# A change to a kernel

A Trainium2 kernel in raw Bass. Each change is traced through the code before it is run; then its result is given, and at the end why.

## The inputs

From the reference program:

~~~python
kernel_name = 'mk_gnn_preln_d2_gnn_r8_32d1f5'
~~~

The reference program's inputs, by name, type and shape:

~~~text
x: float32 [12500, 128]
src: int32 [200000]
dst: int32 [200000]
edge_type_4: int32 [200000]
edge_weight: float32 [200000]
L0_gnn_W1: float32 [4, 128, 128]
L0_gnn_root1: float32 [128, 128]
L0_gnn_b1: float32 [128]
L0_gnn_W2: float32 [4, 128, 128]
L0_gnn_root2: float32 [128, 128]
L0_gnn_b2: float32 [128]
L1_gnn_W: float32 [128, 128]
L1_gnn_b: float32 [128]
~~~

## The kernel

This version passes the check below. Parts that the changes do not touch are left out, as marked.

~~~python
import concourse.bass as bass
from concourse import mybir
from contextlib import ExitStack
P = 128
CG = 4
UG = 4
UC = CG * UG
RING = 4
NSLOT = RING * UC
W = 48
XR = 4
BT = 7
EARLY = 6
OB = 8
SE = 4
AE = 8
LEAD = 2
SETTLED = 12
LN_EPS = 1e-5
RANGE_EPS = 1e-8
def build(nc, x, src, dst, etype, weight, W1, root1, b1, W2, root2, b2, W3, b3, out):
    fp32, bf16, i32 = mybir.dt.float32, mybir.dt.bfloat16, mybir.dt.int32
    ALU, ACT, AX = mybir.AluOpType, mybir.ActivationFunctionType, mybir.AxisListType.X
    REDUCE_MAX = bass.bass_isa.ReduceOp.max
    N, D = x.shape
    E = src.shape[0]
    R = W1.shape[0]
    RD = R * D
    NT = -(-N // P)
    last_rows = N - (NT - 1) * P
    ACC = max(NT * P, N + W)
    C = -(-E // P)
    tail_edges = E - (C - 1) * P
    NG = -(-C // CG)
    NU = -(-NG // UG)
    NI = -(-NU // RING)
    NO = NU // SE
    AO = NU // AE
    last_units = NU - (NI - 1) * RING
    last_chunks = C - (NU - 1) * UC
    CT = -(-C // P)
    MB = -(-CT // 4)
    RW = R * W
    NB = NT // BT
    RAW = RING * UG
    SK = UC - CG
    LASTQ = NG - (NU - 1) * UG - 1
    WIN = max(2 * UC * RW, 4 * CT * P)
    full = (CT - 1) * P
    rest = C - full - 1
    LIST_LOADS = (CT > 1) + (rest > 0) + 1 + (tail_edges < P)
# ... lines 52 to 54 left out
    table0 = nc.dram_tensor("table0", (N, D), fp32, kind="Internal").ap()
    table1 = nc.dram_tensor("table1", (NT * P, RD), fp32, kind="Internal").ap()
    table2 = nc.dram_tensor("table2", (NT * P, 2 * D), fp32, kind="Internal").ap()
# ... lines 58 to 61 left out
    with ctx:
        def sb(name, shape, dt=fp32):
            return ctx.enter_context(nc.sbuf_tensor(name, shape, dt))
        def sem(name):
            return ctx.enter_context(nc.semaphore(name))
        acc = sb("acc", [P, ACC])
        src_col, code_col = sb("src_col", [P, C], i32), sb("code_col", [P, C], i32)
        key_col, rel, key0 = sb("key_col", [P, C]), sb("rel", [P, C]), sb("key0", [P, C])
# ... lines 70 to 77 left out
        single_src, single_type = sb("single_src", [NO, P], i32), sb("single_type", [NO, P], i32)
# ... lines 79 to 84 left out
        window = win[:, 0:NSLOT * W].rearrange("p (s w) -> p s w", w=W)
        gwindow = win[:, 0:RD]
        lists = [win[:, a * CT * P:(a + 1) * CT * P] for a in range(4)]
        sums = sb("sums", [P, 2, UG, RW])
        x_rows = sb("x_rows", [P, XR, D])
        h_rows = sb("h_rows", [P, XR, D])
        hT = sb("hT", [P, 2, P])
        tile_T = sb("tile_T", [P, 2, P])
        st = sb("st", [P, 2, RD])
        gagg = st[:, 0, :]
        first_f = st[:, 1, 0:P]
        W1s, W2s = sb("W1s", [P, R, D]), sb("W2s", [P, R, D])
        W3s, W3T = sb("W3s", [P, D]), sb("W3T", [P, D])
        root1s, root2s = sb("root1s", [P, D]), sb("root2s", [P, D])
        b1s, b2s = sb("b1s", [P, 1]), sb("b2s", [P, 1])
        b3z, b3row = sb("b3z", [P, D]), sb("b3row", [P, D])
        ident = sb("ident", [P, P])
        zeros = sb("zeros", [P, P])
        row0 = sb("row0", [P, P])
        iota = sb("iota", [P, RD])
        eps = sb("eps", [P, 1])
        stats = sb("stats", [P, 2, BT, 6])
        mv = sb("mv", [P, 2, BT, 2])
        std, rstd, shift = (sb(n, [P, 2, BT]) for n in ("std", "rstd", "shift"))
        ext, extg = sb("ext", [P, 5]), sb("extg", [P, 5])
        extm, extb = sb("extm", [5, 1]), sb("extb", [5, P])
        wscale = sb("wscale", [P, 1])
        small = sb("small", [1, 4])
        flag = sb("flag", [1, 1], i32)
        gtmp = sb("gtmp", [P, 6])
        bank = [ctx.enter_context(nc.psum_tensor(f"bank{k}", [P, 512], fp32)) for k in range(8)]
        list_ps, first_ps, base_ps, w3_ps, ext_ps, extg_ps = bank[4:8], bank[3], bank[0], bank[5], bank[6], bank[7]
        half_ps, mix_ps, wide_ps, own0_ps, turn_ps = bank[0:4], bank[4], bank[5], bank[6], bank[7]
        own_ps = turn_ps[:, P:2 * P]
        agg_ps, fin_ps, end_ps = bank[0:4], bank[4:6], bank[7]
        HC = UC // 2
        iota_ps = bank[6][:, 0:W]
        match_ps = bank[6][:, 64:64 + HC * W].rearrange("p (c w) -> p c w", w=W)
        s_first, s_first_f, s_first_t = sem("s_first"), sem("s_first_f"), sem("s_first_t")
        s_list = [sem(f"s_list{k}") for k in range(4)]
        s_weights = sem("s_weights")
        s_const, s_const_d = sem("s_const"), sem("s_const_d")
        s_cast_a, s_cast_d = sem("s_cast_a"), sem("s_cast_d")
        s_turned = sem("s_turned")
        s_copied_d, s_copied_a = sem("s_copied_d"), sem("s_copied_a")
        s_base, s_base_c = sem("s_base"), sem("s_base_c")
        s_ext, s_ext_t, s_ext_b, s_extg = sem("s_ext"), sem("s_ext_t"), sem("s_ext_b"), sem("s_extg")
        s_flag = sem("s_flag")
        s_w3, s_w3c = sem("s_w3"), sem("s_w3c")
        s_clear = sem("s_clear")
        s_step = sem("s_step")
        s_hold = sem("s_hold")
        s_idx, s_eq, s_window = sem("s_idx"), sem("s_eq"), sem("s_window")
        s_row = [[sem(f"s_row{g}_{k}") for k in range(CG - 1)] for g in range(RING * UG)]
        s_tail = [sem(f"s_tail{k}") for k in range(last_chunks)]
        s_agg, s_acc = sem("s_agg"), sem("s_acc")
        s_begun = sem("s_begun")
        s_single = [[sem(f"s_single{r}{b}") for b in range(2)] for r in range(3)]
        s_single_at = sem("s_single_at")
        s_single_list = sem("s_single_list")
        s_by_act = [sem(f"s_by_act{b}") for b in range(2)]
        s_idx_part, s_agg_part = sem("s_idx_part"), sem("s_agg_part")
        s_stats, s_mv, s_std, s_rstd, s_shift, s_norm, s_tab = (
            sem(n) for n in ("s_stats", "s_mv", "s_std", "s_rstd", "s_shift", "s_norm", "s_tab"))
        s_wide, s_half, s_sums, s_mix = (sem(n) for n in ("s_wide", "s_half", "s_sums", "s_mix"))
        s_hturn, s_hT, s_own0, s_own0_add = (sem(n) for n in ("s_hturn", "s_hT", "s_own0", "s_own0_add"))
        s_prep, s_fin, s_fin_a, s_fin_d = (sem(n) for n in ("s_prep", "s_fin", "s_fin_a", "s_fin_d"))
        s_own, s_own_sb, s_zero = sem("s_own"), sem("s_own_sb"), sem("s_zero")
        s_load = [sem(f"s_load{k}") for k in range(2)]
        s_hload = [sem(f"s_hload{k}") for k in range(2)]
        s_x, s_tabled = [sem(f"s_x{b}") for b in range(NB)], [sem("s_tabled_a"), sem("s_tabled_b")]
        s_stored = [sem("s_stored0"), sem("s_stored1")]
        s_gidx, s_grow = sem("s_gidx"), sem("s_grow")
        s_gs, s_gwindow, s_gagg, s_gagg_sb, s_gmix, s_gacc = (
            sem(n) for n in ("s_gs", "s_gwindow", "s_gagg", "s_gagg_sb", "s_gmix", "s_gacc"))
        def wait(eng, s, v):
            if isinstance(v, int) and v <= 0:
                return
            eng.wait_ge(s, v)
        def hold(eng, at=None):
            if not isinstance(at, int):
                eng.sem_inc(s_hold)
        def first(b, n):
            return isinstance(b, int) and b < n
        def units(unit, first_unit=0):
            for u in range(first_unit, NU):
                unit(u // RING, u % RING)
        def fours(eng, tile):
            for v in range(XR):
                tile(v, v, 0)
            with eng.Fori(1, NT // XR) as i:
                for v in range(XR):
                    tile(i * XR + v, v, i)
            for v in range(NT % XR):
                tile(NT // XR * XR + v, v, NT // XR)
        def groups_of(u):
            return range(UG) if not isinstance(u, int) else range(min(UG, NG - u * UG))
        def chunks_of(u):
            return UC if not isinstance(u, int) else min(UC, C - u * UC)
        def group_chunks(u, q):
            return CG if not isinstance(u, int) else min(CG, C - (u * UG + q) * CG)
        def columns(t, n=1):
            return acc[:, bass.ds(t * P, n * P)]
        def rows_signal(u, k):
            return s_tail[k] if u == NU - 1 else s_row[u % RING * UG + k // CG][min(k % CG, CG - 2)]
        def by_sp(r, u):
            return u % SE == SE - 1 and (r > 0 or u >= SE)
        def is_single(r, u, k=SK):
            return k == SK and (by_sp(r, u) or by_act(r, u))
        def by_act(r, u):
            return r > 0 and u % AE == 1 and AE < u < AO * AE
        def act_number(r, u):
            return (r - 1) * (AO - 1) + u // AE - 1
        def single_number(r, j):
            return r * NO + j - 1
        def single_buffer(n):
            return spare[:, n % 2, :]
        def single_gathers(r, u):
            units_so_far = [(p, w) for p in range(r + 1) for w in range(u % RING, NU - 1 if p < r else u + 1, RING)]
            return 16 * sum(not is_single(p, w) for p, w in units_so_far)
# ... lines 205 to 221 left out
        def chunk_rows(r, u, k):
            if is_single(r, u, k) and by_act(r, u):
                return spare_a[:, act_number(r, u) % 2, :]
            if is_single(r, u, k):
                return single_buffer(single_number(r, u // SE))
            return rows[:, u % RING * UC + k, :]
        def paced(r, u, k):
            return k % CG == 1 and (r > 0 or u >= SETTLED)
        def pairs_of(s):
            return len(range(s, NT // 2, 2))
        def stored_by(r, s, n):
            return 16 * ((0, NT // 2, NT // 2 + pairs_of(s))[r] + n)
        def loaded_by(t, n):
            return 16 * (n + 1 + (isinstance(t, int) and t >= NT - 2))
        def x_loads(s):
            return 16 * (pairs_of(s) + ((NT // 2 - 1) % 2 == s))
        def fin_of(t, s):
            return end_ps if isinstance(t, int) and t == NT - 1 else fin_ps[s]
        def inner_of(t, s):
            return hT[:, 0, :] if isinstance(t, int) and t == NT - 1 else tile_T[:, s, :]
        def wide_row_of(t, s):
            if isinstance(t, int) and t == NT - 1:
                return sums[:, 0, :, :].rearrange("p g w -> p (g w)")[:, 0:RD]
            return st[:, s, :]
        def agg_of(u, v, q):
            return agg_ps[v + 1] if u == NU - 1 and q == LASTQ else agg_ps[v]
        def wide_of(t):
            return half_ps[t - (NT - 2)] if isinstance(t, int) and t >= NT - 2 else wide_ps
        def block(b):
            return acc[:, b * BT * P:(b + 1) * BT * P].rearrange("p (t d) -> p t d", d=D)
        def block_parts(b):
            if b < NB - 1:
                return [(0, BT, P)]
            return [(0, BT - 1, P), (BT - 1, BT, last_rows)]
        ZB = EARLY
        TURNS = (1, 2, 0, 3)
        TABLED = [16 * sum(len(block_parts(b)) for b in bs) for bs in (range(ZB), range(ZB, NB))]
        def x_blocks(b):
            return 16 * len(block_parts(b))
# ... lines 261 to 265 left out
            def load_block(b):
                for lo, hi, n in block_parts(b):
                    eng.dma_start(block(b)[0:n, lo:hi, :],
                                  x[(b * BT + lo) * P:(b * BT + hi - 1) * P + n, :].rearrange("(t p) d -> p t d", p=n)
                                  ).then_inc(s_x[b], 16)
# ... lines 271 to 286 left out
            def tile_rows(t):
                return last_rows if t == NT - 1 else P
            def load_pair(to, fr, t, signal):
                s = t % XR
                if t < NT - 2:
                    eng.dma_start(to[:, s:s + 2, :], fr[t * P:(t + 2) * P, :].rearrange("(a p) d -> p a d", p=P)
                                  ).then_inc(signal[s // 2], 16)
                else:
                    for k in range(2):
                        n = tile_rows(t + k)
                        eng.dma_start(to[0:n, s + k, :], fr[(t + k) * P:(t + k) * P + n, :]).then_inc(signal[s // 2], 16)
# ... lines 298 to 324 left out
            def table1_out(t):
                eng.wait_ge(s_fin_a, t + 1)
                eng.dma_start(table1[t * P:(t + 1) * P, :], wide_row_of(t, t % 2)).then_inc(s_stored[t % 2], 16)
            def next_h(t):
                eng.wait_ge(s_hturn, t + 1)
                load_pair(h_rows, table0, t - 1 + XR, s_hload)
            def next_x(t):
                eng.wait_ge(s_own, t + 1)
                load_pair(x_rows, x, t - 1 + XR, s_load)
            def table2_out(t):
                s = t // 2 % 2
                eng.wait_ge(s_fin_a, t + (NT + 2))
                eng.wait_ge(s_fin_d, t + 2)
                eng.dma_start(table2[t * P:(t + 2) * P, :].rearrange("(a p) d -> p a d", p=P),
                              st[:, s, :].rearrange("p (a d) -> p a d", a=2)).then_inc(s_stored[s], 16)
            def load_x2(t):
                s = t % XR
                eng.dma_start(x_rows[:, s:s + 2, :], table2[t * P:(t + 2) * P, D:2 * D].rearrange("(a p) d -> p a d", p=P)
                              ).then_inc(s_load[s // 2], 16)
            def first_x2():
                table_stored(2)
                eng.wait_ge(s_own, NT)
                for t in range(0, XR, 2):
                    load_x2(t)
            def table_stored(r):
                for s in range(2):
                    eng.wait_ge(s_stored[s], stored_by(r, s, 0))
# ... lines 352 to 386 left out
            def singles(r, u):
                if u < 2:
                    if r > 0:
                        single_rows(r, 0, u * P // 2, (u + 1) * P // 2)
                else:
                    j, part = divmod(u + 2, SE)
                    if 0 < j < NO:
                        single_rows(r, j, part * P // SE, (part + 1) * P // SE)
# ... lines 395 to 421 left out
        def _(eng):
# ... lines 423 to 430 left out
            def gather(table, slot, signal):
                eng.indirect_dma_start(
                    out=rows[:, slot, :], out_offset=None, in_=table[:, :],
                    in_offset=bass.IndirectOffsetOnAxis(ap=idx[:, slot:slot + 1], axis=0)).then_inc(signal, 16)
            def gather_unit(table, r, i, v):
                u = i * RING + v
# ... lines 437 to 452 left out
            def table_ready(r):
                if r == 0:
                    for k in range(2):
                        eng.wait_ge(s_tabled[k], TABLED[k])
                else:
                    for s in ((1, 0) if r == 1 else (0, 1)):
                        eng.wait_ge(s_stored[s], stored_by(r, s, 0))
            def fast(r):
                table_ready(r)
                units(lambda i, v: gather_unit(gathered[r], r, i, v), first_unit=0 if r else RING)
            def general(r):
                table_ready(r)
                with eng.Fori(0, C) as c:
                    eng.wait_ge(s_gidx, c + (r * C + 1))
                    hold(eng)
                    gather(gathered[r], 0, s_grow)
# ... lines 469 to 479 left out
        def _(eng):
            def root_of_var(e, p, n):
                eng.wait_ge(s_mv, e + 1)
                eng.activation(std[:, p, 0:n], mv[:, p, 0:n, 1], ACT.Sqrt, bias=eps[:, 0:1]).then_inc(s_std, 1)
            def normalise(out_rows, in_rows, p, k):
                n = out_rows.shape[0]
                return eng.activation(out_rows, in_rows, ACT.Relu, bias=shift[0:n, p, k:k + 1], scale=rstd[0:n, p, k:k + 1])
            def table_rows(b, last):
                if b < last:
                    root_of_var(b + 1, (b + 1) % 2, BT)
                eng.wait_ge(s_shift, b + 1)
                for lo, hi, n in block_parts(b):
                    for t in range(lo, hi):
                        a = block(b)[0:n, t, :]
                        ins = normalise(a, a, b % 2, t)
                ins.then_inc(s_tab, 1)
            eng.wait_ge(s_const_d, N_CONST_D)
            root_of_var(0, 0, BT)
# ... lines 498 to 501 left out
            part = lists[0][0:C - full, full:full + P]
            eng.activation(part, part.bitcast(i32), ACT.Copy).then_inc(s_cast_a, 1)
            table_rows(EARLY - 1, EARLY - 1)
            def copy_lists(a):
                for t in range(MB):
                    n = TURNS.index(a) * MB + t
                    w = min(512, C - t * 512)
                    eng.wait_ge(s_turned, n + 1)
                    eng.activation((type_col if a == 0 else w_col)[:, t * 512:t * 512 + w], list_ps[n % 4][:, 0:w],
                                   ACT.Copy).then_inc(s_copied_a, 1)
            copy_lists(0)
            copy_lists(3)
# ... lines 514 to 516 left out
            def clear_early():
                eng.wait_ge(s_tabled[0], TABLED[0])
                eng.memzero(acc[:, 0:ZB * BT * P]).then_inc(s_zero, 1)
            eng.wait_ge(s_weights, 16 * N_WEIGHTS)
            eng.wait_ge(s_flag, 1)
            narrow = eng.value_load(flag[0:1, 0:1], min_val=0, max_val=1)
            def own_turned(t, s):
                eng.wait_ge(s_hturn, t + 1)
                eng.activation(hT[:, s, :], turn_ps[:, 0:P], ACT.Copy).then_inc(s_hT, 1)
            def prep(r, t, s):
                if not isinstance(t, int):
                    wait(eng, s_fin, t + (r * NT - 1))
                hold(eng, t)
                if r == 0:
                    eng.activation(inner_of(t, s), columns(t), ACT.Relu, bias=b1s[:, 0:1]).then_inc(s_prep, 1)
                else:
                    eng.activation(tile_T[:, s, :], columns(t), ACT.Copy).then_inc(s_prep, 1)
            def wide_out(t, s, n):
                if not isinstance(t, int) or t < NT - 1:
                    wait(eng, s_stored[s], n * 16)
                eng.wait_ge(s_fin, t + 1)
                eng.activation(wide_row_of(t, s), wide_of(t)[:, :], ACT.Copy).then_inc(s_fin_a, 1)
            def own_out(t):
                eng.wait_ge(s_own, t + 1)
                hold(eng, t)
                eng.activation(columns(t), own_ps, ACT.Identity, bias=b2s[:, 0:1]).then_inc(s_own_sb, 1)
            def finish0(t, s, n):
                if not isinstance(t, int):
                    wide_out(t, s, n)
                    own_out(t)
                    return
                own_out(t)
                if t < NT - 1:
                    wait(eng, s_stored[s], n * 16)
                eng.activation(wide_row_of(t, s), wide_of(t)[:, :], ACT.Copy).then_inc(s_fin_a, 1)
            def finish1(t, v, n, events):
                s = v % 2
                root_of_var(t + events, s, 1)
                eng.wait_ge(s_shift, t + (events + 1))
                if not isinstance(t, int):
                    eng.wait_ge(s_stored[v // 2], n * 16 + stored_by(1, 0, 0))
                normalise(st[:, v // 2, s * 2 * D:s * 2 * D + D], fin_of(t, s)[:, 0:D], s, 0).then_inc(s_fin_a, 1)
            def finish1_last(events):
                t = NT - 2
                h = t // 2 % 2
                root_of_var(t + events, 0, 2)
                eng.wait_ge(s_shift, t + (events + 1))
                for k in range(2):
                    normalise(st[:, h, k * 2 * D:k * 2 * D + D], fin_of(t + k, k)[:, 0:D], 0, k).then_inc(s_fin_a, 1)
            def first_round():
                def sums_out(u, v, h, w):
                    eng.wait_ge(s_half, u * 2 + (h + 1))
                    eng.activation(sums[:, v % 2, 2 * h:2 * h + w, :].rearrange("p g w -> p (g w)"),
                                   half_ps[v % 2 * 2 + h][:, 0:w * RW], ACT.Copy).then_inc(s_sums, 1)
                def unit(i, v):
                    u = i * RING + v
                    for q in range(UG):
                        n = group_chunks(u, q) if first(u, RING) else 0
                        g, p = u * UG + q, q % 2
                        if n:
                            root_of_var(NB + g, p, n)
                        if q == 0 and not first(u, 3):
                            finish0(u - 3, (v - 3) % 2, i * 2 + (v - 3) // 2)
                        if q < 2 and not first(u, 1):
                            sums_out(u - 1, v - 1, q, 2)
                        if q == 2 and u != 0:
                            own_turned(u, v % 2)
                        if n:
                            eng.wait_ge(s_shift, NB + g + 1)
                            for k in range(n):
                                slot = rows[:, v * UC + q * CG + k, :]
                                ins = normalise(slot, slot, p, k)
                            ins.then_inc(s_norm, 1)
                        if q == UG - 1 and u == 0:
                            own_turned(u, v % 2)
                        if q == 2 and u == 1:
                            clear_early()
                        if q == UG - 1 and not first(u, 2):
                            eng.wait_ge(s_acc, u * UG)
                            prep(0, u - 2, v % 2)
# ... lines 597 to 605 left out
                for t in range(NT - 3, NT):
                    own_out(t)
            def act_rows(r, u):
                j, part = divmod(u + AE - 1, AE)
                if not 0 < j < AO:
                    return
                n = act_number(r, j * AE + 1)
                if part == 0:
                    if j == 1:
                        eng.wait_ge(s_single_at, 7)
                        for s in range(2):
                            eng.wait_ge(s_stored[s], stored_by(r, s, 0))
                    if n > 1:
                        r0, j0 = divmod(n - 2, AO - 1)
                        eng.wait_ge(s_agg, r0 * NU + (j0 + 1) * AE + 2)
                table = in_bytes[r]
                for p in range(part * P // AE, (part + 1) * P // AE, OB):
                    found = nc.values_load_multi_w_load_instructions(
                        act_at[r - 1][j:j + 1, p:p + OB], engines=(mybir.EngineType.Activation,), min_val=0,
                        max_val=table.shape[1] - row_bytes,
                        skip_runtime_bounds_check_because="the lists name nodes of the graph alone")[1]
                    for k in range(OB):
                        eng.dma_start(spare_a[p + k:p + k + 1, n % 2, :].bitcast(mybir.dt.uint8),
                                      table[0:1, bass.ds(found[k], row_bytes)]).then_inc(s_by_act[n % 2], 16)
            def fast(r):
                def unit(i, v):
                    u = i * RING + v
                    if r == 1 and not first(u, 2):
                        finish1(u - 2, (u - 2) % XR, (u - 2) // XR, NB + RAW)
                    if not first(u, 1):
                        eng.wait_ge(s_acc, u * UG + (r * NG + UG) if not isinstance(u, int) else r * NG + min(u * UG + UG, NG))
                        prep(r, u - 1, (v - 1) % 2)
                    act_rows(r, u)
                units(unit)
                prep(r, NT - 1, (NT - 1) % 2)
                if r == 1:
                    finish1_last(NB + RAW)
            def general(r):
                if r == 0:
                    clear_early()
                    with eng.Fori(0, C) as c:
                        with eng.Fori(0, NT) as v:
                            event = c * NT + v + 1
                            eng.wait_ge(s_gagg, event)
                            eng.activation(gagg, agg_ps[0][:, :], ACT.Copy).then_inc(s_gagg_sb, 1)
                eng.wait_ge(s_gacc, (r + 1) * C * NT)
                def tile(t, v, i):
                    s = v % 2
                    if r == 0:
                        own_turned(t, s)
                        eng.wait_ge(s_own0_add, t + 1)
                    prep(r, t, s)
                    if r == 0:
                        finish0(t, s, i * 2 + v // 2)
                    elif r == 1:
                        finish1(t, v, i, NB)
                fours(eng, tile)
            with eng.If(narrow == 1):
# ... lines 664 to 670 left out
        def _(eng):
# ... lines 672 to 674 left out
            def copied(n):
                a, t = TURNS[n // MB], n % MB
                return (s_copied_a, t + 1 + (MB if a == 3 else 0)) if a in (0, 3) else (s_copied_d, (a - 1) * MB + t + 1)
            cast = ((s_cast_a, 1), (s_cast_d, 1), (s_cast_d, 2), (s_list[3], 16 * LIST_LOADS))
            for n in range(4 * MB):
# ... lines 680 to 688 left out
                for t in range(4 * t4, min(4 * t4 + 4, CT)):
                    k = min(P, C - t * P)
                    ins = eng.transpose(list_ps[n % 4][:, (t % 4) * P:(t % 4) * P + k], lists[a][0:k, t * P:(t + 1) * P],
                                        ident[0:k, 0:k])
                ins.then_inc(s_turned, 1)
            eng.wait_ge(s_copied_a, 2 * MB)
            eng.wait_ge(s_ext, 1)
# ... lines 696 to 705 left out
            def mix(rhs, w):
                for k in range(R):
                    ins = eng.matmul(mix_ps[:, 0:w], W1s[:, k, :], rhs(k), start=(k == 0), stop=(k == R - 1))
                return ins
            def own_turn(i, t, slot):
                eng.wait_ge(s_hload[slot // 2], loaded_by(t, i))
                if not isinstance(t, int):
                    wait(eng, s_own_sb, t - 2)
                eng.transpose(turn_ps[:, 0:P], h_rows[:, slot, :], ident[:, :]).then_inc(s_hturn, 1)
            def own0(t, s):
                eng.wait_ge(s_hT, t + 1)
                if not isinstance(t, int) or t == NT - 1:
                    wait(eng, s_own0_add, t)
                eng.matmul(own0_ps[:, 0:P], root1s[:, :], hT[:, s, :], start=True, stop=True).then_inc(s_own0, 1)
            def wide_in(t, s):
                eng.wait_ge(s_prep, t + 1)
                if not isinstance(t, int):
                    wait(eng, s_fin_a, t)
                eng.matmul(wide_of(t)[:, :], inner_of(t, s), W2s[:, :, :].rearrange("p r d -> p (r d)"),
                           start=True, stop=True).then_inc(s_fin, 1)
            def own_in(t, s, x_slot):
                if isinstance(t, int):
                    eng.wait_ge(s_load[x_slot // 2], loaded_by(t, t // XR))
                wait(eng, s_own_sb, t)
                eng.matmul(own_ps, root2s[:, :], inner_of(t, s), start=True, stop=False)
                eng.matmul(own_ps, x_rows[:, x_slot, :], ident[:, :], start=False, stop=True).then_inc(s_own, 1)
            def finish0(t, s, x_slot):
                wide_in(t, s)
                own_in(t, s, x_slot)
            def finish(r, t, s):
                eng.wait_ge(s_prep, t + (r * NT + 1))
                if r == 1 and first(t, 2):
                    eng.wait_ge(s_fin_a, NT)
                    eng.wait_ge(s_acc, NG)
                elif first(t, 2):
                    eng.wait_ge(s_fin_a, 2 * NT)
                    wait(eng, s_fin_d, t + (NT - 1))
                elif not isinstance(t, int):
                    if r == 1:
                        eng.wait_ge(s_fin_a, t + (NT - 1))
                    eng.wait_ge(s_fin_d, t + ((r - 1) * NT - 1))
                if r == 1:
                    eng.transpose(fin_of(t, s)[:, 0:D], tile_T[:, s, :], ident[:, :]).then_inc(s_fin, 1)
                else:
                    eng.matmul(fin_of(t, s)[:, 0:D], tile_T[:, s, :], W3T[:, :], start=True, stop=True).then_inc(s_fin, 1)
            def first_round():
                def mix_unit(u, v, w):
                    eng.wait_ge(s_sums, u * 2 + 2)
                    mix(lambda k: sums[:, v % 2, 0:w, k * W:(k + 1) * W], w * W).then_inc(s_mix, 1)
                def unit(i, v):
                    u = i * RING + v
                    for q in range(UG):
                        h = q // 2
                        if q in groups_of(u):
                            n = group_chunks(u, q)
                            g = u * UG + q
                            raw = first(u, RING)
                            for k in range(n):
                                if not raw:
                                    wait_rows(eng, 0, u, q * CG + k)
                                if k == 0 and (raw or g == RING * UG):
                                    eng.wait_ge(s_wide, g + 1)
                                    if q % 2 == 0:
                                        wait(eng, s_sums, u * 2 + (h - 3))
                                    if raw:
                                        eng.wait_ge(s_norm, g + 1)
                                if k == CG - 1 and not raw and g < NG - 1:
                                    eng.wait_ge(s_wide, g + 2)
                                ins = eng.matmul(half_ps[v % 2 * 2 + h][:, q % 2 * RW:(q % 2 + 1) * RW], chunk_rows(0, u, q * CG + k),
                                                 wide[:, v % 2, q * CG + k, :], start=(k == 0), stop=(k == n - 1))
                                if k == 0:
                                    ins.then_inc(s_begun, 1)
                            if q % 2 == 1 or q == groups_of(u)[-1]:
                                ins.then_inc(s_half, 1)
                        if q == (0 if u == NU - 1 else 1) and not first(u, 1):
                            mix_unit(u - 1, v - 1, UG)
                            own_turn(i, u, v)
                        if q == 1 and u == NU - 1:
                            own0(u, v % 2)
                    if u == 0:
                        own_turn(i, u, v)
                    if u < NU - 1:
                        own0(u, v % 2)
                        if not first(u, 2):
                            finish0(u - 2, v % 2, (v - 2) % XR)
# ... lines 791 to 796 left out
            def fast(r):
                def unit(i, v):
                    u = i * RING + v
                    if u < RING:
                        if r > 1:
                            eng.wait_ge(s_acc, r * NG)
                        eng.wait_ge(s_window, u * 2 + ((r - 1) * 2 * NU + 2))
                    for q in groups_of(u):
                        n = group_chunks(u, q)
                        if u == NU - 1 and q == LASTQ:
                            eng.wait_ge(s_acc, r * NG + (u - 2) * UG)
                        for k in range(n):
                            slot = v * UC + q * CG + k
                            wait_rows(eng, r, u, q * CG + k)
                            if k == CG - 1 and q == UG - 1 and RING - 1 <= u < NU - 1:
                                eng.wait_ge(s_window, u * 2 + ((r - 1) * 2 * NU + 4))
                            ins = eng.matmul(agg_of(u, v, q)[:, q * W:(q + 1) * W], chunk_rows(r, u, q * CG + k), window[:, slot, :],
                                             start=(k == 0), stop=(k == n - 1))
                            if k == 0:
                                ins.then_inc(s_begun, 1)
                        if q == groups_of(u)[-1]:
                            ins.then_inc(s_agg, 1)
                        if u == NU - 1 and q == LASTQ - 1:
                            ins.then_inc(s_agg_part, 1)
                        if q == 1 and not first(u, 2):
                            finish(r, u - 2, v % 2)
                if r == 1:
                    eng.wait_ge(s_sums, 2 * NU)
                    eng.wait_ge(s_fin_a, NT)
                units(unit)
                for t in range(NT - 2, NT):
                    finish(r, t, t % 2)
            def general(r):
                with eng.Fori(0, C) as c:
                    eng.wait_ge(s_grow, c * 16 + (r * C * 16 + 16))
                    hold(eng)
                    with eng.Fori(0, NT) as v:
                        event = c * NT + v + (r * C * NT + 1)
                        eng.wait_ge(s_gwindow, event)
                        if r == 0:
                            eng.matmul(agg_ps[0][:, :], rows[:, 0, :], gwindow, start=True, stop=True).then_inc(s_gagg, 1)
                            eng.wait_ge(s_gagg_sb, event)
                            mix(lambda k: gagg[:, k * P:(k + 1) * P], P).then_inc(s_gmix, 1)
                        else:
                            eng.matmul(mix_ps[:, 0:P], rows[:, 0, :], gwindow[:, 0:P], start=True, stop=True).then_inc(s_gmix, 1)
                def tile(t, v, i):
                    if r == 0:
                        own_turn(i, t, v)
                        own0(t, v % 2)
                        finish0(t, v % 2, v)
                    else:
                        finish(r, t, v % 2)
# ... lines 849 to 861 left out
        def _(eng):
            steps = [0]
            def link(ins):
                steps[0] += 1
                ins.then_inc(s_step, 1)
                eng.wait_ge(s_step, steps[0])
# ... lines 868 to 877 left out
            def mean_and_var(e, p, sources):
                hold(eng, e)
                for k, rows_k in enumerate(sources):
                    ins = eng.bn_stats(stats[0:rows_k.shape[0], p, k, :], rows_k)
                ins.then_inc(s_stats, 1)
                eng.wait_ge(s_stats, e + 1)
                hold(eng, e)
                for k, rows_k in enumerate(sources):
                    n = rows_k.shape[0]
                    ins = eng.bn_aggr(mv[0:n, p, k, :], stats[0:n, p, k, :])
                ins.then_inc(s_mv, 1)
            def scale_and_shift(e, p, n):
                eng.wait_ge(s_std, e + 1)
                eng.reciprocal(rstd[:, p, 0:n], std[:, p, 0:n]).then_inc(s_rstd, 1)
                eng.wait_ge(s_rstd, e + 1)
                eng.scalar_tensor_tensor(out=shift[:, p, 0:n], in0=mv[:, p, 0:n, 0], scalar=-1.0, in1=rstd[:, p, 0:n],
                                         op0=ALU.mult, op1=ALU.mult).then_inc(s_shift, 1)
            def table_stats(b):
                eng.wait_ge(s_x[b], x_blocks(b))
                mean_and_var(b, b % 2, [block(b)[0:n, t, :] for lo, hi, n in block_parts(b) for t in range(lo, hi)])
# ... lines 898 to 965 left out
            def clear_rest():
                eng.wait_ge(s_tabled[1], TABLED[1])
                eng.memset(acc[:, ZB * BT * P:ACC], 0.0).then_inc(s_zero, 1)
            eng.wait_ge(s_single_list, 64)
            eng.tensor_scalar(single_at[0][:, :], single_src[:, :], float(row_bytes), None, ALU.mult).then_inc(s_single_at, 1)
            eng.tensor_scalar(single_at[2][:, :], single_src[:, :], float(2 * row_bytes), None, ALU.mult).then_inc(s_single_at, 1)
            eng.tensor_scalar(single_at[1][:, :], single_type[:, :], float(row_bytes), None, ALU.mult).then_inc(s_single_at, 1)
            eng.tensor_scalar(act_at[1][:, :], act_src[:, :], float(2 * row_bytes), None, ALU.mult).then_inc(s_single_at, 1)
            eng.tensor_scalar(act_at[0][:, :], act_type[:, :], float(row_bytes), None, ALU.mult).then_inc(s_single_at, 1)
            eng.wait_ge(s_single_at, 5)
            eng.scalar_tensor_tensor(out=act_at[0][:, :], in0=act_src[:, :], scalar=float(R * row_bytes),
                                     in1=act_at[0][:, :], op0=ALU.mult, op1=ALU.add).then_inc(s_single_at, 1)
            eng.scalar_tensor_tensor(out=single_at[1][:, :], in0=single_src[:, :], scalar=float(R * row_bytes),
                                     in1=single_at[1][:, :], op0=ALU.mult, op1=ALU.add).then_inc(s_single_at, 1)
            eng.wait_ge(s_flag, 1)
            narrow = eng.value_load(flag[0:1, 0:1], min_val=0, max_val=1)
            def codes():
                link(eng.scalar_tensor_tensor(out=code_col[:, :], in0=src_col[:, :], scalar=float(R), in1=type_col[:, :],
                                              op0=ALU.mult, op1=ALU.add))
            def bases(u, n):
                return nc.values_load_multi_w_load_instructions(
                    base_i[0:1, bass.ds(u * UG, n)], engines=(mybir.EngineType.DVE,), min_val=0, max_val=N - 1,
                    skip_runtime_bounds_check_because="the lists name nodes of the graph alone")[1]
            def add(r, g, base, sums_ps):
                a = acc[:, bass.ds(base, W)]
                if r > 0 or g % UG or g < RING * UG:
                    wait(eng, s_acc, g + r * NG)
                eng.tensor_tensor(a, a, sums_ps, ALU.add).then_inc(s_acc, 1)
            def add_own0(t):
                a = columns(t)
                if not isinstance(t, int) or t == NT - 1:
                    eng.wait_ge(s_own0, t + 1)
                eng.tensor_tensor(a, a, own0_ps[:, 0:P], ALU.add).then_inc(s_own0_add, 1)
            def finish1(t, v, n, events):
                s = v % 2
                eng.wait_ge(s_fin, t + (NT + 1))
                mean_and_var(t + events, s, [fin_of(t, s)[:, 0:D]])
                eng.wait_ge(s_stored[v // 2], n * 16 + stored_by(1, 0, 0))
                eng.tensor_tensor(st[:, v // 2, s * 2 * D + D:s * 2 * D + 2 * D], fin_of(t, s)[:, 0:D], b3row[:, :], ALU.add).then_inc(s_fin_d, 1)
                eng.tensor_copy(columns(t), zeros[:, :]).then_inc(s_zero, 1)
                scale_and_shift(t + events, s, 1)
            def finish1_last(events):
                t = NT - 2
                h = t // 2 % 2
                eng.wait_ge(s_fin, t + (NT + 2))
                mean_and_var(t + events, 0, [fin_of(t + k, k)[:, 0:D] for k in range(2)])
                eng.wait_ge(s_stored[h], t // XR * 16 + stored_by(1, 0, 0))
                for k in range(2):
                    eng.tensor_tensor(st[:, h, k * 2 * D + D:k * 2 * D + 2 * D], fin_of(t + k, k)[:, 0:D], b3row[:, :],
                                      ALU.add).then_inc(s_fin_d, 1)
                scale_and_shift(t + events, 0, 2)
                for k in range(2):
                    eng.tensor_copy(columns(t + k), zeros[:, :]).then_inc(s_zero, 1)
            def stored_out(t):
                h = t % XR // 2
                eng.wait_ge(s_stored[h], t // XR * 16 + stored_by(2, h, 0))
            def loaded_x2(t):
                h = t % XR // 2
                eng.wait_ge(s_load[h], t // XR * 16 + (x_loads(h) + 16))
            def finish2(t, v, n):
                h, s = v // 2, v % 2
                eng.wait_ge(s_fin, t + (2 * NT + 1))
                if not isinstance(t, int):
                    eng.wait_ge(s_stored[h], n * 16 + stored_by(2, h, 0))
                    eng.wait_ge(s_load[h], n * 16 + (x_loads(h) + 16))
                eng.tensor_tensor(st[:, h, s * D:(s + 1) * D], fin_of(t, s)[:, 0:D], x_rows[:, v, :], ALU.add).then_inc(s_fin_d, 1)
            def sums_ready(r):
                if r == 1:
                    eng.wait_ge(s_own_sb, NT)
                elif r == 2:
                    eng.wait_ge(s_zero, NT + 2)
            def table_rows(to, fr, r):
                if r == 2:
                    return eng.tensor_scalar(to, fr, 2.0, None, ALU.mult)
                return eng.tensor_copy(to, fr)
            def take_idx(c, v, n, r=0):
                to, of = idx[:, v * UC:v * UC + n], src_col[:, c:c + n]
                if r == 1:
                    eng.scalar_tensor_tensor(out=to, in0=of, scalar=float(R), in1=type_col[:, c:c + n],
                                             op0=ALU.mult, op1=ALU.add).then_inc(s_idx, 1)
                else:
                    table_rows(to, of, r).then_inc(s_idx, 1)
            def half_idx(u, h, signal):
                eng.wait_ge(s_half, u * 2 + h + 1)
                lo, c = u * UC + h * HC, (u + RING) * UC + h * HC
                eng.tensor_copy(idx[:, lo:lo + HC], src_col[:, c:c + HC]).then_inc(signal, 1)
            def first_round():
                def adds(u, v, w):
                    base = bases(u, w)
                    if u == NU - 1:
                        add_own0(u)
                    if first(u, 1):
                        clear_rest()
                        eng.wait_ge(s_zero, 2)
                    eng.wait_ge(s_mix, u + 1)
                    if first(u, RING) or u == NU - 1:
                        wait(eng, s_own0_add, u + (u == NU - 1))
                        wait(eng, s_acc, u * UG)
                    for q in range(w):
                        add(0, u * UG + q, base[q], mix_ps[:, q * W:(q + 1) * W])
                def unit(i, v):
                    u = i * RING + v
                    for q in range(UG):
                        n = group_chunks(u, q) if q in groups_of(u) else 0
                        g, p = u * UG + q, q % 2
                        raw = n if first(u, RING) else 0
                        if raw:
                            for k in range(n):
                                wait_rows(eng, 0, u, q * CG + k)
                            mean_and_var(NB + g, p, [rows[:, v * UC + q * CG + k, :] for k in range(n)])
                        if n:
                            if q == 0 and not first(u, 2):
                                eng.wait_ge(s_half, u * 2 - 2)
                            if q == 1 and not first(u, RING):
                                eng.wait_ge(s_own0_add, u - 1)
                            if q == 2 and not first(u, 1):
                                eng.wait_ge(s_own0, u)
                            if q == 3 and not first(u, 1):
                                eng.wait_ge(s_acc, u * UG)
                                add_own0(u - 1)
                            for k in range(n):
                                c = u * UC + (q * CG + k)
                                ins = eng.tensor_scalar(wide[:, v % 2, q * CG + k, :], iota[:, 0:RW], key0[:, bass.ds(c, 1)],
                                                        sw_col[:, bass.ds(c, 1)], ALU.is_equal, ALU.mult)
                            ins.then_inc(s_wide, 1)
                            if raw:
                                scale_and_shift(NB + g, p, n)
                        if q == 0 and 1 <= u <= RING:
                            half_idx(u - 1, 1, s_idx)
                        if q == UG - 1 and u < RING:
                            half_idx(u, 0, s_idx_part)
                        if q == 1 and u > RING and u + RING - 1 < NU:
                            eng.wait_ge(s_half, u * 2)
                            take_idx(u * UC + (RING - 1) * UC, (v - 1) % RING, chunks_of(u + RING - 1))
                        if q == 2 and not first(u, 1):
                            adds(u - 1, v - 1, UG)
                        if q == 3 and not n:
                            eng.wait_ge(s_acc, u * UG)
                            add_own0(u - 1)
                units(unit)
                adds(NU - 1, NU - 1, NG - (NU - 1) * UG)
            def fast(r):
                wt = sw_col if r < 2 else w_col
                def weigh(c, v, h, n, u):
                    lo, n = h * HC, min(HC, n - h * HC)
                    slots = window[:, v * UC + lo:v * UC + lo + n, :]
                    part = u * 2 + ((r - 1) * 2 * NU + h + 1)
                    wait(eng, s_window, part - 1)
                    eng.tensor_tensor(match_ps[:, 0:n, :], iota_ps.unsqueeze(1).to_broadcast([P, n, W]),
                                      rel[:, bass.ds(c + lo, n)].unsqueeze(2).to_broadcast([P, n, W]),
                                      ALU.is_equal).then_inc(s_eq, 1)
                    eng.wait_ge(s_eq, part)
                    eng.tensor_tensor(slots, match_ps[:, 0:n, :],
                                      wt[:, bass.ds(c + lo, n)].unsqueeze(2).to_broadcast([P, n, W]),
                                      ALU.mult).then_inc(s_window, 1)
                if r == 1:
                    eng.wait_ge(s_half, 2 * NU)
                    eng.wait_ge(s_own0_add, NT)
                    link(eng.tensor_copy(iota_ps, iota[:, 0:W]))
                for u in range(RING):
                    take_idx(u * UC, u, UC, r)
                for u in range(RING):
                    for h in range(2):
                        weigh(u * UC, u, h, UC, u)
                sums_ready(r)
                def unit(i, v):
                    u = i * RING + v
                    ahead = not isinstance(u, int) or u + RING < NU
                    n = chunks_of(u + RING) if ahead else 0
                    c = u * UC + RING * UC
                    if r == 2 and u > 1 and u % 2 == 0:
                        stored_out(u - 2)
                    elif r == 2 and u > 0:
                        loaded_x2(u - 1)
                    base = bases(u, len(groups_of(u)))
                    if not first(u, 2):
                        finish(u - 2, (u - 2) % XR, (u - 2) // XR)
                    if u < NU - 1:
                        eng.wait_ge(s_agg, u + ((r - 1) * NU + 1))
                    else:
                        eng.wait_ge(s_agg_part, r)
                    if ahead:
                        take_idx(c, v, n, r)
                    for q in groups_of(u):
                        if u == NU - 1 and q == LASTQ:
                            eng.wait_ge(s_agg, r * NU)
                        add(r, u * UG + q, base[q], agg_of(u, v, q)[:, q * W:(q + 1) * W])
                        if ahead and q % 2 == 1:
                            weigh(c, v, q // 2, n, u + RING)
                def finish(t, v, n):
                    if r == 1:
                        finish1(t, v, n, NB + RAW)
                    else:
                        finish2(t, v, n)
                units(unit)
                if r == 1:
                    finish1_last(NB + RAW)
                else:
                    stored_out(NT - 2)
                    for t in range(NT - 2, NT):
                        finish2(t, t % XR, t // XR)
            def general(r):
                code, weights = ((src_col, sw_col), (code_col, sw_col), (src_col, w_col))[r]
                if r == 0:
                    codes()
                    eng.wait_ge(s_clear, 1)
                    clear_rest()
                    eng.wait_ge(s_zero, 2)
                sums_ready(r)
                pre, per = 3, 8 if r == 0 else 2
                with eng.Fori(0, C) as c:
                    start, at, wt, ty, ok, key = (gtmp[:, k:k + 1] for k in range(6))
                    done = c * (NT * per + pre) + (0, C * (NT * 8 + 3), C * (NT * 10 + 6))[r]
                    table_rows(idx[:, 0:1], code[:, bass.ds(c, 1)], r).then_inc(s_gidx, 1)
                    eng.memset(start, 0.0).then_inc(s_gs, 1)
                    eng.tensor_copy(wt, weights[:, bass.ds(c, 1)]).then_inc(s_gs, 1)
                    eng.tensor_scalar(ty, type_col[:, bass.ds(c, 1)], float(P), 1.0, ALU.mult, ALU.add).then_inc(s_gs, 1)
                    with eng.Fori(0, NT) as v:
                        event = c * NT + v + (r * C * NT + 1)
                        so_far = done + v * per + pre
                        eng.wait_ge(s_gs, so_far)
                        eng.tensor_tensor(at, key_col[:, bass.ds(c, 1)], start, ALU.subtract).then_inc(s_gs, 1)
                        if r == 0:
                            eng.wait_ge(s_gs, so_far + 1)
                            eng.tensor_scalar(ok, at, 0.0, None, ALU.is_ge).then_inc(s_gs, 1)
                            eng.tensor_scalar(key, at, float(P), None, ALU.is_lt).then_inc(s_gs, 1)
                            eng.wait_ge(s_gs, so_far + 3)
                            eng.tensor_tensor(ok, ok, key, ALU.mult).then_inc(s_gs, 1)
                            eng.tensor_tensor(at, at, ty, ALU.add).then_inc(s_gs, 1)
                            eng.wait_ge(s_gs, so_far + 5)
                            eng.tensor_tensor(at, at, ok, ALU.mult).then_inc(s_gs, 1)
                            eng.wait_ge(s_gs, so_far + 6)
                            eng.tensor_scalar(at, at, -1.0, None, ALU.add).then_inc(s_gs, 1)
                        eng.wait_ge(s_gs, so_far + (per - 1))
                        width = RD if r == 0 else P
                        eng.tensor_scalar(gwindow[:, 0:width], iota[:, 0:width], at, wt,
                                          ALU.is_equal, ALU.mult).then_inc(s_gwindow, 1)
                        eng.tensor_scalar(start, start, float(P), None, ALU.add).then_inc(s_gs, 1)
                        a = columns(v)
                        eng.wait_ge(s_gmix, event)
                        eng.tensor_tensor(a, a, mix_ps[:, 0:P], ALU.add).then_inc(s_gacc, 1)
                        eng.wait_ge(s_gacc, event)
                def tile(t, v, i):
                    if r == 0:
                        add_own0(t)
                    elif r == 1:
                        finish1(t, v, i, NB)
                    else:
                        finish2(t, v, i)
# ... lines 1215 to 1222 left out
N_CONST_D = 3
N_WEIGHTS = 8
_INS = ['x', 'src', 'dst', 'edge_type_4', 'edge_weight', 'L0_gnn_W1', 'L0_gnn_root1', 'L0_gnn_b1', 'L0_gnn_W2',
        'L0_gnn_root2', 'L0_gnn_b2', 'L1_gnn_W', 'L1_gnn_b']
def kernel(**inputs):
# ... lines 1228 to 1233 left out
    for name in _INS:
        a = _np.ascontiguousarray(inputs[name])
        arrays[f"in_{name}_dram"] = a
        args.append(nc.dram_tensor(f"in_{name}_dram", a.shape, _mybir.dt.from_np(a.dtype), kind="ExternalInput").ap())
    x = inputs['x']
    args.append(nc.dram_tensor("out_0_dram", tuple(x.shape), _mybir.dt.float32, kind="ExternalOutput").ap())
# ... lines 1240 to 1243 left out
~~~

## The check

Each version is built for the chip and then run in the instruction-level simulator with its race detector on. The run must end, and the outputs must be finite and agree with the reference within bounds. A version can fail by a data race, a semaphore race, a deadlock, NaN or inf, wrong values, a read of memory that it has not written, or a refusal by the build. The simulator fills memory that was never written with NaN and refuses most reads of bytes that still belong to an earlier tile.

## Change 1, to the kernel above

~~~diff
--- before.py
+++ after.py
@@ -106,6 +106,7 @@
         stats = sb("stats", [P, 2, BT, 6])
         mv = sb("mv", [P, 2, BT, 2])
         std, rstd, shift = (sb(n, [P, 2, BT]) for n in ("std", "rstd", "shift"))
+        side_v, side_a = sb("side_v", [P, 32]), sb("side_a", [P, 32])
         ext, extg = sb("ext", [P, 5]), sb("extg", [P, 5])
         extm, extb = sb("extm", [5, 1]), sb("extb", [5, P])
         wscale = sb("wscale", [P, 1])
@@ -157,6 +158,7 @@
         s_gidx, s_grow = sem("s_gidx"), sem("s_grow")
         s_gs, s_gwindow, s_gagg, s_gagg_sb, s_gmix, s_gacc = (
             sem(n) for n in ("s_gs", "s_gwindow", "s_gagg", "s_gagg_sb", "s_gmix", "s_gacc"))
+        s_side_v, s_side_a = s_gagg, s_gagg_sb
         def wait(eng, s, v):
             if isinstance(v, int) and v <= 0:
                 return
@@ -627,6 +629,16 @@
                     for k in range(OB):
                         eng.dma_start(spare_a[p + k:p + k + 1, n % 2, :].bitcast(mybir.dt.uint8),
                                       table[0:1, bass.ds(found[k], row_bytes)]).then_inc(s_by_act[n % 2], 16)
+            def columns_by_list(u):
+                j = u % NO
+                wait(eng, s_side_a, u)
+                for p in range(0, 32, 16):
+                    at = nc.values_load_multi_w_load_instructions(
+                        single_type[j:j + 1, p:p + 16], engines=(mybir.EngineType.Activation,), min_val=0, max_val=R - 1,
+                        skip_runtime_bounds_check_because="the lists name relations alone")[1]
+                    for k in range(16):
+                        ins = eng.activation(side_a[:, p + k:p + k + 1], key0[:, bass.ds(at[k], 1)], ACT.Copy)
+                ins.then_inc(s_side_a, 1)
             def fast(r):
                 def unit(i, v):
                     u = i * RING + v
@@ -636,6 +648,8 @@
                         eng.wait_ge(s_acc, u * UG + (r * NG + UG) if not isinstance(u, int) else r * NG + min(u * UG + UG, NG))
                         prep(r, u - 1, (v - 1) % 2)
                     act_rows(r, u)
+                    if r == 2:
+                        columns_by_list(u)
                 units(unit)
                 prep(r, NT - 1, (NT - 1) % 2)
                 if r == 1:
@@ -1104,6 +1118,16 @@
                             add_own0(u - 1)
                 units(unit)
                 adds(NU - 1, NU - 1, NG - (NU - 1) * UG)
+            def columns_by_list(u):
+                j = u % NO
+                wait(eng, s_side_v, u)
+                for p in range(0, 32, 16):
+                    at = nc.values_load_multi_w_load_instructions(
+                        single_type[j:j + 1, p:p + 16], engines=(mybir.EngineType.DVE,), min_val=0, max_val=R - 1,
+                        skip_runtime_bounds_check_because="the lists name relations alone")[1]
+                    for k in range(16):
+                        ins = eng.tensor_scalar(side_v[:, p + k:p + k + 1], key0[:, bass.ds(at[k], 1)], 1.0, None, ALU.mult)
+                ins.then_inc(s_side_v, 1)
             def fast(r):
                 wt = sw_col if r < 2 else w_col
                 def weigh(c, v, h, n, u):
@@ -1152,6 +1176,8 @@
                         add(r, u * UG + q, base[q], agg_of(u, v, q)[:, q * W:(q + 1) * W])
                         if ahead and q % 2 == 1:
                             weigh(c, v, q // 2, n, u + RING)
+                    if r == 2:
+                        columns_by_list(u)
                 def finish(t, v, n):
                     if r == 1:
                         finish1(t, v, n, NB + RAW)
~~~

### Trace

1. The diff by hunk.
- Allocation: `side_v`, `side_a`, each `[P, 32]` fp32, 128 bytes per partition.
- Names: `s_side_v, s_side_a = s_gagg, s_gagg_sb`, two existing semaphores under second names.
- ScalarE: a helper reads `single_type` into registers, 16 at a time, and copies `key0` columns to `side_a`.
- ScalarE `fast`: the helper runs at the end of each unit when `r == 2`.
- VectorE: the same helper with `tensor_scalar` into `side_v`.
- VectorE `fast`: the helper runs after the adds and weighs of each unit when `r == 2`.

2. Shapes. `block_parts` needs NT as a multiple of 7, and one tile is finished per unit, so NU = NT. `W2s` viewed as r·d fills a 512-column bank, so R = 4 and RD = 512. N = 8000 with E = 128000 fits these conditions (deduced): NT = 63, NB = 9, C = 1000, NG = 250, NU = 63, NO = 15, AO = 7. The following steps use these values.

3. Space. The large items per partition are `acc` 32256 bytes, `rows` 64·512 = 32768, `win` max(6144, 4096)·4 = 24576, about eight C-wide columns at 4000 each, `sums` 6144, `st` 4096, the weights and `iota` about 9 KB, and the row buffers about 6 KB. The sum is near 150 KB against about 208 KB usable. Growth of 256 bytes is small.

4. Is the semaphore alias dangerous? The increments of `s_gagg` are in the PE's `general`: `eng.matmul(agg_ps[0]...).then_inc(s_gagg, 1)` when `r == 0`. Its wait is ScalarE's `eng.wait_ge(s_gagg, event)` in `general(0)`. `s_gagg_sb` is incremented there and awaited by PE in `general(0)`. The new uses lie in `fast(2)`. Every engine with a fast and a general path selects with the same `flag`, through `with eng.If(narrow == 1)`; the lines that follow are left out, but the general path starts from `clear_early()` and `clear_rest()`, which `first_round` also performs, so the two paths are alternatives. On the fast path both semaphores stand at 0 when round 2 begins. Nothing printed on that path increments or awaits them otherwise.

5. Counts on VectorE. Unit 0: `wait(eng, s_side_v, 0)` returns without a wait, 32 instructions follow, and the last increments to 1. Unit 1 waits for 1. Unit 30 waits for 30. Unit 62 waits for 62 and leaves 63. Only VectorE increments it, so exactly one increment meets each threshold. Could it hang? Each wait is on an increment attached to an instruction issued earlier on the same queue, so it is always met. ScalarE has the same counts on `s_side_a`.

6. Are the repeated writes of `side_v` ordered? Unit u writes the same 32 columns as unit u−1. Within a unit the columns are distinct: p = 0 gives 0..15, p = 16 gives 16..31. The increment is on column 31's instruction alone. The Trainium skill, in its PSUM page, states that ScalarE and VectorE queues are strict FIFO and that an increment attached to an engine instruction fires at completion. The last completion therefore stands for the 31 before it. The wait comes before the first rewrite. No other engine touches either buffer, and the two engines have separate buffers.

7. Who wrote `single_type` before the VectorE load? VectorE ran `eng.wait_ge(s_single_list, 64)` before `tensor_scalar(single_at[1][:, :], single_type[:, :], ...)`, which reads the whole `[NO, P]` tensor. All rows are therefore written. j = u % 15 runs 0..14, then repeats; unit 62 gives j = 2. Columns 0:16 and 16:32 are within P = 128. It is allocated by its own `sb` call and no printed line writes it after the DMA.

8. Who orders it for ScalarE? ScalarE has no printed wait on `s_single_list`. In round 1, `act_rows(1, 1)`: divmod(1 + 7, 8) = (1, 0), 0 < 1 < 7, and part == 0 with j == 1 runs `eng.wait_ge(s_single_at, 7)`. All seven increments are by VectorE after its wait for 64. Two of them follow the wait for 5, and reaching 7 requires every one. That wait precedes every instruction of `fast(2)` on the queue, so unit 0 of round 2 is covered too.

9. Are the indices legal? `single_type` holds relation numbers: multiplied by `row_bytes` and added to src·R·`row_bytes` it forms a byte address in a row of relations. Values are 0..3, matching `max_val=R - 1`, and `key0[:, bass.ds(at[k], 1)]` stays inside C = 1000 columns. If the 1.0 scaling or dtype mattered: the value is loaded from an i32 tensor, as `base_i` and `act_at` are.

10. Is `key0` ready and stable? Round 0's VectorE reads `key0[:, bass.ds(c, 1)]` for c from 0 on all partitions to build `wide`. Its writer is in lines left out, but columns 0..3 were consumed in unit 0. For ScalarE, the chain is that read, `s_wide`, a PE matmul, `s_half`, then ScalarE's wait in `sums_out`. The write of `key0` comes before all of this. No later printed line writes `key0`, so both engines only read it in round 2.

11. Operands. ScalarE: `activation` Copy, SBUF fp32 `[P,1]` in and out. VectorE: `tensor_scalar` with one SBUF input and an fp32 immediate. Partition start is 0 and addresses are 4-byte multiples. Two engines reading one SBUF column is no conflict. VectorE has a single SBUF input, so the quadrant hang does not arise. Copy is a filler present in every table set.

12. Registers. Sixteen values live at once is more than the 8 of `act_rows` (`OB = 8`) and the 4 of `bases`. On VectorE `base` is dead by then, since the adds precede the helper; on ScalarE `found` is dead after the DMAs. The Trainium skill does not say how many registers an engine has. Nothing printed puts 16 above the limit; this remains a small risk of a build refusal.

13. Neighbours. On VectorE the helper comes after the unit's adds and weighs; it only delays the next `stored_out` or `loaded_x2`. On ScalarE it follows `act_rows` and delays `prep` of the next unit, which needs `s_acc` from VectorE; VectorE's helper waits on nothing from ScalarE. In unit 0 of round 2, PE, GpSimd and SP depend on the old increments only. No new cross-engine edge exists, so no cycle forms. Outputs never read `side_v` or `side_a`, so values are unchanged.

14. Weighing. No certain or possible fault was found. The riskiest new access is ScalarE's load from `single_type`, closed by `eng.wait_ge(s_single_at, 7)` in round 1. The remaining doubt is the live register count and the unseen branch lines. The forecast is that the version passes.

Verdict before the run: it passes the check (chance of passing: 87 in 100).

### Result

The version passed the check. It also gave the right result on a Trainium2 chip.

## Why change 1 passed

A near version failed with a data race:

~~~text
RaceCondition: Single-core race (core 0)
WRITE(acc) without proper synchronization with prior op READ(acc) which is DVE instruction #4104, but this WRITE is only synchronized with DVE instructions through #4091.
Prior Instruction I-100883 : DVE TensorScalarPtr out=[dt.float32@side_v_set+11:[[32, 128], [1, 1]]] in=[dt.float32@acc_set:R[DVE_tmp_100886][[12548, 128], [1, 1]], 1] op0=AluOpType.mult reverse0=False op1=AluOpType.bypass reverse1=False apply_transpose=False is_tensor_scalar_addr=False is_scalar_tensor_tensor=False is_tensor_tensor_scan=False negate_second_output=False 
[cut]
~~~

From that version to this one:

~~~diff
--- before.py
+++ after.py
@@ -159,4 +159,5 @@
         s_gs, s_gwindow, s_gagg, s_gagg_sb, s_gmix, s_gacc = (
             sem(n) for n in ("s_gs", "s_gwindow", "s_gagg", "s_gagg_sb", "s_gmix", "s_gacc"))
+        s_side_v, s_side_a = s_gagg, s_gagg_sb
         def wait(eng, s, v):
             if isinstance(v, int) and v <= 0:
@@ -631,10 +632,12 @@
             def columns_by_list(u):
                 j = u % NO
+                wait(eng, s_side_a, u)
                 for p in range(0, 32, 16):
                     at = nc.values_load_multi_w_load_instructions(
-                        single_src[j:j + 1, p:p + 16], engines=(mybir.EngineType.Activation,), min_val=0, max_val=N - 1,
-                        skip_runtime_bounds_check_because="the lists name nodes of the graph alone")[1]
+                        single_type[j:j + 1, p:p + 16], engines=(mybir.EngineType.Activation,), min_val=0, max_val=R - 1,
+                        skip_runtime_bounds_check_because="the lists name relations alone")[1]
                     for k in range(16):
-                        eng.activation(side_a[:, p + k:p + k + 1], acc[:, bass.ds(at[k], 1)], ACT.Copy)
+                        ins = eng.activation(side_a[:, p + k:p + k + 1], key0[:, bass.ds(at[k], 1)], ACT.Copy)
+                ins.then_inc(s_side_a, 1)
             def fast(r):
                 def unit(i, v):
@@ -1118,10 +1121,12 @@
             def columns_by_list(u):
                 j = u % NO
+                wait(eng, s_side_v, u)
                 for p in range(0, 32, 16):
                     at = nc.values_load_multi_w_load_instructions(
-                        single_src[j:j + 1, p:p + 16], engines=(mybir.EngineType.DVE,), min_val=0, max_val=N - 1,
-                        skip_runtime_bounds_check_because="the lists name nodes of the graph alone")[1]
+                        single_type[j:j + 1, p:p + 16], engines=(mybir.EngineType.DVE,), min_val=0, max_val=R - 1,
+                        skip_runtime_bounds_check_because="the lists name relations alone")[1]
                     for k in range(16):
-                        eng.tensor_scalar(side_v[:, p + k:p + k + 1], acc[:, bass.ds(at[k], 1)], 1.0, None, ALU.mult)
+                        ins = eng.tensor_scalar(side_v[:, p + k:p + k + 1], key0[:, bass.ds(at[k], 1)], 1.0, None, ALU.mult)
+                ins.then_inc(s_side_v, 1)
             def fast(r):
                 wt = sw_col if r < 2 else w_col
~~~

The easiest place to break is the DVE queue itself: each added read must be ordered against later writes of its source, and each unit rewrites the same 32 columns of `side_v`.

The near version shows the first half. Its helper read `acc[:, bass.ds(at[k], 1)]`. The message gives a DVE read of `acc` as #4104, and a later write of `acc` synchronized with DVE only through #4091. The writer is not named. It is likely the next unit's first `eng.tensor_tensor(a, a, sums_ps, ALU.add)`, whose `wait(eng, s_acc, g + r * NG)` covers the adds before the helper but not the helper's reads, which were issued after those adds. In the printed lines only VectorE writes `acc` in round 2, so the message implies the rule: on VectorE, queue order alone does not satisfy the detector, even for a read before a write.

Here the source is `key0`, which no printed line writes in round 2, so the read has no later writer. The rewrite of `side_v` is closed by `ins.then_inc(s_side_v, 1)` on the last instruction and `wait(eng, s_side_v, u)` before the next unit's first. ScalarE has the same pair on `s_side_a`. The two reused semaphores are otherwise used, in printed lines, only in round 0 of `general`. `single_type` is ready through `s_single_list` on VectorE and `eng.wait_ge(s_single_at, 7)` on ScalarE.

The trace in hindsight. The forecast was right. Steps 5, 6 and 10 decided it: exact counts, ordered rewrites, a source that stays unwritten.

Step 2 is false: "N = 8000", "NT = 63", "NO = 15, AO = 7". The message's `acc` row of 12548 is N + 48, so N = 12500, NT = NU = 98, NB = 14, NO = 24, AO = 12. C lies in 1553 to 1568.
Step 3: "`acc` 32256 bytes" is 50192, `win` is max(6144, 6656)·4 = 26624 since CT = 13, and columns are about 6.2 KB, so "near 150 KB" is nearer 190.
Step 5: "unit 62 waits for 62 and leaves 63" as the end; the last is unit 97, leaving 98.
Step 7: "j = u % 15"; it is u % 24, and unit 97 gives 1.
Step 8: "0 < 1 < 7" is 0 < 1 < 12.
Step 9: "C = 1000 columns" is at least 1553; the indices 0..3 stay inside either way.

Steps 4 and 10 rested partly on left-out lines. The result settles the register doubt of step 12.

To carry over. When indexed reads are added beside an accumulating loop on the same engine, check whether a wait on an increment at or after those reads, or an explicit drain, stands before the next write of the source, and whether one at or after the earlier writes stands before the rewrite of the reused destination; reading a buffer that is no longer written removes the first need.
